# A change to a kernel

A Trainium2 kernel in raw Bass. Each change is traced through the code before it is run; then its result is given, and at the end why.

## The inputs

From the reference program:

~~~python
kernel_name = 'mk_audio_tower_d1_tok_audfeat256_r4_088b6a'
~~~

The reference program's inputs, by name, type and shape:

~~~text
x: float32 [16, 4, 375]
L0_tok_conv_w: float32 [9, 4, 4, 3]
L0_tok_conv_b: float32 [9, 4]
L0_tok_bn_gamma: float32 [9, 4]
L0_tok_bn_beta: float32 [9, 4]
L0_tok_bn_mean: float32 [9, 4]
L0_tok_bn_var: float32 [9, 4]
L0_tok_out_w: float32 [64, 4, 1]
L0_tok_out_b: float32 [64]
L0_attn_ln_gamma: float32 [64]
L0_attn_ln_beta: float32 [64]
L0_attn_W_qkv: float32 [768, 64]
L0_attn_W_gate: float32 [256, 64]
L0_attn_b_gate: float32 [256]
L0_attn_W_final: float32 [64, 256]
L0_attn_b_final: float32 [64]
L0_ffn_weight: float32 [1, 8, 64, 64]
L0_ffn_proj_w: float32 [8, 64]
L0_ffn_proj_b: float32 [8]
L0_ffn_scale: float32 [1, 1, 64]
~~~

## The kernel

This version passes the check below. Parts that the changes do not touch are left out, as marked.

~~~python
from contextlib import ExitStack
import concourse.bass as bass
from concourse import mybir
F32 = mybir.dt.float32
F16 = mybir.dt.float16
ALU = mybir.AluOpType
ACT = mybir.ActivationFunctionType
AX = mybir.AxisListType
B, CH, N = 16, 4, 375
BLOCKS, TAPS = 9, 3
C = 64
HEADS, D = 8, 32
INNER = HEADS * D
TP, TT = 125, 3
TPAD = TP + 1
HG = 2
E, PATTERNS = 8, 256
PAIRS = C // 2
LOOKS = PAIRS // 2
EPS = 1e-5
SCALE = float(D) ** -0.5
BASE = 256.0
ROUND = 1.5 * 2.0 ** 23
BC = B * CH
CUT = 188
GROUPS = HG * TT
NEG = -1
PLAN = [
    [["tokT", "R3", "look0"], ["q0", "k0", "sum"]],
    [["q1", "k1"], ["final", "look1", "look2"]],
    [["gate0", "look3"], ["gate1", "look4", "v01"]],
    [["v2", "look5", "R0", "look6"], ["sgnT", "look7", "look8"]],
    [["look9", "R1", "look10"], ["logit", "look11", "look12"]],
    [["one0", "look13", "R2"], ["one1", "look14", "look15"]],
]
STAGE = {"tokT": "P", "q0": "P", "q1": "P", "k0": "P", "k1": "P", "gate0": "P", "gate1": "P",
         "v01": "P", "v2": "P", "final": "F", "sgnT": "F", "logit": "F", "one0": "F", "one1": "F",
         "R0": "X", "R1": "X", "R2": "X", "R3": "Y", "sum": "Y"}
STAGE.update({f"look{i}": "X" for i in range(LOOKS)})
FREED_BY_ACT = {"gate0", "gate1", "sgnT", "one0", "one1", "v01", "v2"}
def uses_of(stages):
    return [n for g in PLAN for h in g for n in h if STAGE[n] in stages and n[0] != "R"]
class Ring:
    def __init__(self, stages, used, by_act, by_dve, even, before):
        self.names, self.used, self.by_act, self.by_dve, self.even = uses_of(stages), used, by_act, by_dve, even
        self.before = before
    def bank(self, name):
        return (self.names.index(name) + self.even) % 2
    def filled(self, name):
        return self.used + self.names.index(name) + 1
    def freed(self, name):
        i = self.names.index(name)
        act = name in FREED_BY_ACT
        n = sum((x in FREED_BY_ACT) == act for x in self.names[:i + 1])
        return (self.by_act if act else self.by_dve) + n
    def previous(self, name):
        i = self.names.index(name)
# ... lines 58 to 69 left out
        later = self.before[self.before.index(p) + 1:]
        n = sum((x in FREED_BY_ACT) == act for x in later)
        return act, (self.by_act if act else self.by_dve) - n
def build(nc, x, conv_w, conv_p, out_w, ln_g, ln_b, w_in, gate_b, w_fin, fin_b, experts, proj_w, proj_b,
          scale, c_ident, c_sel, c_sum, c_pat, c_score, c_bias, out):
    with ExitStack() as ctx:
        def sb(name, shape, dt=F32):
            return ctx.enter_context(nc.sbuf_tensor(name, shape, dt))
        def psum(name, shape, dt=F32):
            return ctx.enter_context(nc.psum_tensor(name, shape, dt))
        def sem(name):
            return ctx.enter_context(nc.semaphore(name))
        scores = psum("scores", [128, 2, 2, 512])
        attend = psum("attend", [128, 512])
        packed = psum("packed", [128, 512])
        work = psum("work", [128, 2, 512])
# ... lines 86 to 116 left out
        H = sb("H", [TP, B, TT, C])
# ... lines 118 to 121 left out
        table = sb("table", [128, 2, PAIRS * C], F16)
# ... lines 123 to 127 left out
        stack = [sb(f"stack{i}", [128, 2, 4, HG, N], F16) for i in range(2)]
        vv = [sb(f"vv{i}", [TP, TT, INNER]) for i in range(2)]
        gate = [sb(f"gate{i}", [128, HG, N]) for i in range(2)]
        mx = sb("mx", [TP, 2, 4])
        probs = sb("probs", [TP, 2, 4, N])
        rs = sb("rs", [TP, 2, 4])
        ri = sb("ri", [TP, 2, 4])
        vn = sb("vn", [TP, 2, 4, D])
        att = sb("att", [128, HG, N])
        x3 = [sb(f"x3_{i}", [TP, TT, C]) for i in range(2)]
        c3 = sb("c3", [TP, TT, C])
        q3 = sb("q3", [TP, TT, C])
        z3 = sb("z3", [TP, TT, C])
        st3 = sb("st3", [TP, 4, TT])
        zsg = sb("zsg", [TP, 2, TT, 2, C], F16)
        zxT = [sb(f"zxT{i}", [128, 2, N], F16) for i in range(2)]
        bits = sb("bits", [E, N], F16)
        onehot = [sb(f"onehot{i}", [128, 2, N], F16) for i in range(2)]
        prod = sb("prod", [128, 8, N], F16)
        pk = sb("pk", [128, N])
        dig = sb("dig", [TP, TT, PAIRS])
        yy = sb("yy", [TP, TT, PAIRS, 2])
        yo = sb("yo", [TP, TT, C])
        ld_conv, ld_x, ld_ow, ld_ex, ld_w, ld_c = (sem(n) for n in ("ld_conv", "ld_x", "ld_ow", "ld_ex", "ld_w", "ld_c"))
        consts_set = sem("consts_set")
        ones_set = sem("ones_set")
        bn_ready = sem("bn_ready")
        conv_done = sem("conv_done")
        relu_lo, relu_hi = sem("relu_lo"), sem("relu_hi")
        shifted = sem("shifted")
# ... lines 158 to 164 left out
        work_full, work_act, work_dve = sem("work_full"), sem("work_act"), sem("work_dve")
        zn_ready, pool_link, dve_link = sem("zn_ready"), sem("pool_link"), sem("dve_link")
        high_ready, stacked = sem("high_ready"), sem("stacked")
        scored, max_ready, exp_done = sem("scored"), sem("max_ready"), sem("exp_done")
        sum_inverse, v_ready, av_done, gated = sem("sum_inverse"), sem("v_ready"), sem("av_done"), sem("gated")
# ... lines 170 to 176 left out
        STEPS = B + 3
        LOOP0, LOOP1 = 4, 14
        def stages(s):
            on = {"P": 0 <= s + 1 < B, "F": 0 <= s - 1 < B, "X": 0 <= s - 2 < B, "Y": 0 <= s - 3 < B}
            return "".join(k for k in on if on[k])
# ... lines 182 to 184 left out
        def run_steps(eng, step):
            used = by_act = by_dve = 0
            before = []
            s = -1
            while s < STEPS:
                st = stages(s)
                names = uses_of(st)
                if s == LOOP0:
                    turns = (LOOP1 - LOOP0) // 2
                    with eng.Fori(0, turns) as j:
                        for k in range(2):
                            ring = Ring(st, j * (2 * len(full)) + (used + k * len(full)),
                                        j * (2 * per_act) + (by_act + k * per_act),
                                        j * (2 * per_dve) + (by_dve + k * per_dve),
                                        (used + k * len(full)) % 2, before[-2:] if k == 0 else names[-2:])
                            step(j * 2 + (s + k), (s + k) % 2, st + "A", ring)
                    used, by_act, by_dve = (used + 2 * turns * len(full), by_act + 2 * turns * per_act,
                                            by_dve + 2 * turns * per_dve)
                    s = LOOP1
                else:
                    step(s, s % 2, st + ("A" if 0 <= s < B else ""),
                         Ring(st, used, by_act, by_dve, used % 2, before[-2:]))
                    used += len(names)
                    by_act += sum(n in FREED_BY_ACT for n in names)
                    by_dve += sum(n not in FREED_BY_ACT for n in names)
                    s += 1
                before = before + names
        def transposed_tiles(bank):
            return work[:, bank, :].bitcast(F16)[:, 0:2 * TT * TPAD].rearrange("p (i n) -> p i n", n=TPAD)[:, :, 0:TP]
        def geq(eng, semaphore, count):
            if not isinstance(count, int) or count > 0:
                eng.wait_ge(semaphore, count)
        @block.sync
        def _(sp):
            sp.dma_start(xa[0][0:BC, :], x).then_inc(ld_x, 16)
            sp.dma_start(cw[:], conv_w).then_inc(ld_conv, 16)
            sp.dma_start(cp[:], conv_p).then_inc(ld_conv, 16)
            sp.dma_start(pat[:], c_pat).then_inc(ld_ex, 16)
            sp.dma_start(ex[:], experts).then_inc(ld_ex, 16)
            sp.dma_start(ow[:], out_w).then_inc(ld_ow, 16)
            for r in range(2):
                sp.dma_start(w32[C * r:C * r + C, :], w_in).then_inc(ld_w, 16)
                sp.dma_start(pw32[C * r:C * r + C, :], proj_w).then_inc(ld_w, 16)
            sp.dma_start(wf[:], w_fin).then_inc(ld_w, 16)
            sp.dma_start(gb[:], gate_b).then_inc(ld_w, 16)
            for dst, src in ((ident, c_ident), (sel, c_sel), (sums, c_sum), (score, c_score), (sbias, c_bias),
                             (pb, proj_b)):
                sp.dma_start(dst[:], src).then_inc(ld_c, 16)
            for dst, src in ((lng, ln_g), (lnb, ln_b), (finb, fin_b), (scl, scale)):
                sp.dma_start(dst[:], src.partition_broadcast(TP)).then_inc(ld_c, 16)
            def step(s, par, st, ring):
                if "Y" in st:
                    dst = out[s - 3:s - 2] if isinstance(s, int) else out[bass.ds(sp.snap(s - 3), 1)]
                    sp.wait_ge(y_ready, s - 3 + 1)
                    sp.dma_start(dst.rearrange("o (p t) c -> (o p) t c", t=TT), yo[:]).then_inc(stored, 16)
                if "P" in st:
                    b = s + 1
                    sp.wait_ge(work_dve, ring.freed("k1"))
                    geq(sp, stacked, 256 * b)
                    for r in range(4):
                        qi, ki = r // 2, 2 + r % 2
                        for h in range(4):
                            sp.dma_start(stack[1 - par][D * r:D * r + D, :, h, :, :],
                                         qk[D * h:D * h + D, qi:ki + 1:ki - qi, :, :]).then_inc(stacked, 16)
            run_steps(sp, step)
            sp.wait_ge(stored, 16 * B)
        @block.tensor
        def _(pe):
            def table_mm(i):
                bank = (attend, packed)[i % 2]
                if i == 0:
                    pe.wait_ge(ld_ex, 32)
                if i >= 2:
                    pe.wait_ge(sg_ready, i - 1)
                hp, dg, ch = i // 8, i // 4 % 2, i % 4
                pe.matmul(bank[:], pat[:, 128 * hp:128 * hp + 128], ex[:, dg, 512 * ch:512 * ch + 512],
                          start=True, stop=True).then_inc(tab_done, 1)
            pe.wait_ge(ld_conv, 32)
            pe.wait_ge(ld_x, 16)
            for n in range(BLOCKS):
# ... lines 265 to 269 left out
                for t in range(TAPS):
                    for c in range(2):
# ... lines 272 to 275 left out
                        mm = pe.matmul(scores[BC * c:BC * c + BC, n % 2, 0, lo - cuts[c][0]:hi - cuts[c][0]],
                                       cw[:, n * TAPS + k, :], cur[0:BC, lo - sh:hi - sh],
                                       start=(t == 0), stop=(t == len(spans[c]) - 1), skip_group_check=True)
                mm.then_inc(conv_done, 1)
                table_mm(n)
            pe.wait_ge(x_ready, BLOCKS)
            pe.wait_ge(ones_set, 2)
            pe.wait_ge(ld_ow, 16)
            for i in range(2 * TT):
# ... lines 285 to 287 left out
                pe.matmul(scores[0:TP, i % 4 // 2, i % 2, :], xa[BLOCKS % 2][:, t:N:TT], ow[:, 512 * bh:512 * bh + 512],
                          start=True, stop=True).then_inc(h_done, 1)
            for i in range(BLOCKS, 16):
                table_mm(i)
# ... lines 292 to 296 left out
            def step(s, par, st, ring):
                nxt = 1 - par
                def open_bank(name):
                    prev = ring.previous(name)
                    if prev:
                        pe.wait_ge(work_act if prev[0] else work_dve, prev[1])
                    return work[:, ring.bank(name), :]
                def tokT():
                    pe.wait_ge(zn_ready, s + 2)
                    o = open_bank("tokT").bitcast(F16)
                    for i in range(2):
                        for t in range(TT):
                            mm = pe.transpose(o[:, TPAD * (TT * i + t):TPAD * (TT * i + t) + TP],
                                              zsp[nxt][:, i, t, :, :].rearrange("p a c -> p (a c)"), ident[0:TP, 0:TP])
                    mm.then_inc(work_full, 1)
                def feature_major(name, col, src):
                    if name == "q0":
                        pe.wait_ge(work_dve, ring.freed("tokT"))
                    o = open_bank(name)
                    pe.matmul(o[:, 0:N], wh[:, col:col + 128], znT[:, src, :], start=True, stop=False)
                    pe.matmul(o[:, 0:N], wl[:, col:col + 128], znT[:, src, :], start=False, stop=True).then_inc(work_full, 1)
                def token_major(name, tiles):
                    o = open_bank(name)
                    for j, t in enumerate(tiles):
                        for w in (wh, wl):
                            mm = pe.matmul(o[0:TP, INNER * j:INNER * j + INNER], znT[:, 1, TP * t:TP * t + TP],
                                           w[:, 2 * INNER:3 * INNER], start=(w is wh), stop=(w is wl))
                    mm.then_inc(work_full, 1)
                def final():
                    pe.wait_ge(gated, 2 * (s - 1) + 2)
                    o = open_bank("final")
                    for t in range(TT):
                        for g in range(HG):
                            mm = pe.matmul(o[0:TP, C * t:C * t + C], att[:, g, TP * t:TP * t + TP], wfh[:, g, :],
                                           start=(g == 0), stop=(g == HG - 1))
                    mm.then_inc(work_full, 1)
                def sgnT():
                    pe.wait_ge(split_ready, s)
                    pe.wait_ge(sign_ready, s)
                    o = open_bank("sgnT").bitcast(F16)
                    for i in range(2):
                        for t in range(TT):
                            mm = pe.transpose(o[:, TPAD * (TT * i + t):TPAD * (TT * i + t) + TP],
                                              zsg[:, i, t, :, :].rearrange("p a c -> p (a c)"), ident[0:TP, 0:TP])
                    mm.then_inc(work_full, 1)
                def logit():
                    pe.wait_ge(work_act, ring.freed("sgnT"))
                    o = open_bank("logit")
                    pe.matmul(o[0:E, 0:N], pwh[:], zxT[nxt][:, 0, :], start=True, stop=False)
                    pe.matmul(o[0:E, 0:N], pwl[:], zxT[nxt][:, 0, :], start=False, stop=True).then_inc(work_full, 1)
                def one(i):
                    if i == 0:
                        pe.wait_ge(work_dve, ring.freed("logit"))
                    o = open_bank(f"one{i}")
                    pe.matmul(o[:, 0:N], score[:, 128 * i:128 * i + 128], bits[:], start=True,
                              stop=True).then_inc(work_full, 1)
                def look(r):
                    o = open_bank(f"look{r}")
                    pe.matmul(o[:, 0:N], table[:, 0, 128 * r:128 * r + 128], onehot[par][:, 0, :], start=True, stop=False)
                    pe.matmul(o[:, 0:N], table[:, 1, 128 * r:128 * r + 128], onehot[par][:, 1, :], start=False,
                              stop=True).then_inc(work_full, 1)
                def reduce(q, b):
                    if q == 0:
                        geq(pe, pk_copied, b)
                    if q < 3:
                        pe.wait_ge(work_dve, ring.freed(f"look{4 * q + 3}"))
                    for c in range(4):
                        r = 4 * q + c
                        mm = pe.matmul(packed[32 * c:32 * c + 32, 0:N], sel[:, r, :], prod[:, r % 8, :],
                                       start=(q == 0), stop=(q == 3), skip_group_check=True)
                    mm.then_inc(reduced, 1)
                def total():
                    pe.wait_ge(pk_copied, s - 2)
                    o = open_bank("sum")
                    for t in range(TT):
                        mm = pe.matmul(o[0:TP, PAIRS * t:PAIRS * t + PAIRS], pk[:, TP * t:TP * t + TP], sums[:],
                                       start=True, stop=True)
                    mm.then_inc(work_full, 1)
                def last_reduce():
                    pe.wait_ge(work_dve, ring.by_dve)
                    reduce(3, s - 3)
                def sum_queries(b, g, slot):
                    pe.wait_ge(v_ready, 6 * b + g + 1)
                    if g % TT == 0:
                        geq(pe, gated, 2 * b + g // TT)
                    for h in range(4):
                        mm = pe.matmul(attend[32 * h:32 * h + 32, 0:N], vn[:, slot, h, :], probs[:, slot, h, :],
                                       start=(g % TT == 0), stop=(g % TT == TT - 1), skip_group_check=True)
                    mm.then_inc(av_done, 1)
                todo = {"tokT": tokT, "q0": lambda: feature_major("q0", 0, 1), "q1": lambda: feature_major("q1", 128, 1),
                        "k0": lambda: feature_major("k0", INNER, 1), "k1": lambda: feature_major("k1", INNER + 128, 1),
                        "gate0": lambda: feature_major("gate0", 3 * INNER, 0),
                        "gate1": lambda: feature_major("gate1", 3 * INNER + 128, 0),
                        "v01": lambda: token_major("v01", (0, 1)), "v2": lambda: token_major("v2", (2,)),
                        "final": final, "sgnT": sgnT, "logit": logit, "one0": lambda: one(0), "one1": lambda: one(1),
                        "R0": lambda: reduce(0, s - 2), "R1": lambda: reduce(1, s - 2), "R2": lambda: reduce(2, s - 2),
                        "R3": last_reduce, "sum": total}
                for r in range(LOOKS):
                    todo[f"look{r}"] = lambda r=r: look(r)
                if "A" in st:
                    pe.wait_ge(stacked, 256 * (s + 1))
                for g in range(GROUPS):
                    hg, t = g // TT, g % TT
                    for p in range(2):
                        if "A" in st:
                            geq(pe, exp_done, 24 * s + 4 * (g - 1) + 2 * p + 2)
                            for h in range(2):
                                mm = pe.matmul(scores[0:TP, p, h, 0:N], stack[par][:, 0, 2 * p + h, hg, TP * t:TP * t + TP],
                                               stack[par][:, 1, 2 * p + h, hg, :], start=True, stop=True)
                            mm.then_inc(scored, 1)
                        for name in PLAN[g][p]:
                            if STAGE[name] in st:
                                todo[name]()
                        if p == 1:
                            if g == 0 and "F" in st:
                                sum_queries(s - 1, 5, 1)
                            if g > 0 and "A" in st:
                                sum_queries(s, g - 1, (g - 1) % 2)
            run_steps(pe, step)
        @block.scalar
        def _(act):
            def table_sign(i):
                act.wait_ge(tab_done, i + 1)
                hp, dg, ch = i // 8, i // 4 % 2, i % 4
                act.activation(sg[:, hp, dg, 512 * ch:512 * ch + 512], (attend, packed)[i % 2][:],
                               ACT.Sign).then_inc(sg_ready, 1)
            act.wait_ge(ld_conv, 32)
            for n in range(BLOCKS):
                act.wait_ge(conv_done, n + 1)
                act.activation(hr[:, CUT:N], scores[BC:2 * BC, n % 2, 0, 0:N - CUT], ACT.Relu,
                               bias=cp[BC:2 * BC, 0, n:n + 1]).then_inc(relu_hi, 1)
                table_sign(n)
            for i in range(1, 2 * TT, 2):
# ... lines 430 to 440 left out
            def step(s, par, st, ring):
                nxt = 1 - par
                def high(i):
                    name = ("q0", "q1", "k0", "k1")[i]
                    if name == "q0":
                        geq(act, stacked, 256 * (s + 1))
                    act.wait_ge(work_full, ring.filled(name))
                    act.activation(qk[:, 2 * (i // 2), i % 2, :], work[:, ring.bank(name), 0:N], ACT.Copy,
                                   scale=(-SCALE if i < 2 else 1.0)).then_inc(high_ready, 1)
                def gates(i):
                    name = f"gate{i}"
                    if i == 0:
                        geq(act, gated, 2 * s)
                    act.wait_ge(work_full, ring.filled(name))
                    act.activation(gate[nxt][:, i, :], work[:, ring.bank(name), 0:N], ACT.Tanh, bias=gbh[:, i:i + 1],
                                   scale=0.5).then_inc(work_act, 1)
                def values(name, t, n):
                    if name == "v01":
                        geq(act, v_ready, 6 * s)
                    act.wait_ge(work_full, ring.filled(name))
                    act.activation(vv[nxt][:, t:t + n, :].rearrange("p t c -> p (t c)"),
                                   work[0:TP, ring.bank(name), 0:INNER * n], ACT.Copy).then_inc(work_act, 1)
                def sign():
                    act.wait_ge(cen_ready, s)
                    for r in range(2):
                        a = act.activation(zsg[:, 1, :, r, :], c3[:], ACT.Sign)
                    a.then_inc(sign_ready, 1)
                def transposed():
                    act.wait_ge(work_full, ring.filled("sgnT"))
                    act.activation(zxT[nxt][:].rearrange("p a (t n) -> p (a t) n", t=TT),
                                   transposed_tiles(ring.bank("sgnT")), ACT.Copy).then_inc(work_act, 1)
                def one(i):
                    name = f"one{i}"
                    act.wait_ge(work_full, ring.filled(name))
                    act.activation(onehot[nxt][:, i, :], work[:, ring.bank(name), 0:N], ACT.Relu,
                                   bias=sbias[:, i:i + 1]).then_inc(work_act, 1)
                def copy_packed():
                    act.wait_ge(reduced, 4 * (s - 3) + 4)
                    act.activation(pk[:], packed[:, 0:N], ACT.Copy).then_inc(pk_copied, 1)
                todo = {"q0": lambda: high(0), "q1": lambda: high(1), "k0": lambda: high(2), "k1": lambda: high(3),
                        "gate0": lambda: gates(0), "gate1": lambda: gates(1), "v01": lambda: values("v01", 0, 2),
                        "v2": lambda: values("v2", 2, 1), "sgnT": transposed, "one0": lambda: one(0),
                        "one1": lambda: one(1), "R3": copy_packed}
                for g in range(GROUPS):
                    for p in range(2):
                        if "A" in st:
                            act.wait_ge(max_ready, 12 * s + 2 * g + p + 1)
                            if p == 0:
                                geq(act, av_done, 6 * s + g - 1)
                            for h in range(2):
                                i = 2 * p + h
                                act.activation(probs[:, g % 2, i, :], scores[0:TP, p, h, 0:N], ACT.Exp, scale=-1.0,
                                               bias=mx[:, g % 2, i:i + 1],
                                               accum_out=rs[:, g % 2, i:i + 1]).then_inc(exp_done, 1)
                        for name in PLAN[g][p]:
                            if STAGE[name] in st and name in todo:
                                todo[name]()
                        if g == 2 and p == 0 and "F" in st:
                            sign()
            run_steps(act, step)
        @block.vector
        def _(dve):
            link = [0]
            def then(ins):
                link[0] += 1
                ins.then_inc(dve_link, 1)
                dve.wait_ge(dve_link, link[0])
            for i in range(2):
                dve.memset(xa[i][BC:BC + 1, :], 1.0).then_inc(ones_set, 1)
            dve.wait_ge(ld_conv, 32)
            for n in range(BLOCKS):
                cur, new = xa[n % 2], xa[(n + 1) % 2]
                dve.wait_ge(conv_done, n + 1)
                dve.tensor_scalar(hr[:, 0:CUT], scores[0:BC, n % 2, 0, 0:CUT], cp[0:BC, 0, n:n + 1], 0.0,
                                  ALU.add, ALU.max).then_inc(relu_lo, 1)
                dve.wait_ge(relu_lo, n + 1)
                dve.wait_ge(relu_hi, n + 1)
                dve.wait_ge(shifted, n + 1)
                dve.scalar_tensor_tensor(new[0:BC, :], hr[:], bn_s[:, n:n + 1], xt[:], ALU.mult, ALU.add).then_inc(x_ready, 1)
            for i in range(0, 2 * TT, 2):
                t, bh = i // 2, i % 2
                dve.wait_ge(h_done, i + 1)
                dve.tensor_copy(H[:, 8 * bh:8 * bh + 8, t, :],
                                scores[0:TP, i % 4 // 2, 0, :].rearrange("p (b c) -> p b c", c=C)).then_inc(h_copied_v, 1)
            dve.wait_ge(h_copied_v, TT)
            dve.wait_ge(h_copied_a, TT)
            s1, v1, m1 = stat[:, 0], stat[:, 1], stat[:, 4]
            dve.tensor_reduce(s1, H[:], AX.X, ALU.add).then_inc(ln_v, 1)
            dve.wait_ge(ln_v, 1)
            dve.scalar_tensor_tensor(cen[:].rearrange("p b t c -> p (b t) c"),
# ... lines 531 to 538 left out
            dve.wait_ge(ln_a, 1)
            dve.tensor_reduce(v1, sq[:], AX.X, ALU.add).then_inc(ln_v, 1)
            dve.wait_ge(sg_ready, 16)
            dve.scalar_tensor_tensor(table[:], sg[:, :, 1, :], BASE, sg[:, :, 0, :], ALU.mult, ALU.add).then_inc(tab_ready, 1)
            dve.wait_ge(ld_c, 160)
            def step(s, par, st, ring):
                nxt = 1 - par
                def tokT():
                    dve.wait_ge(work_full, ring.filled("tokT"))
                    dve.tensor_copy(znT[:].rearrange("p a (t n) -> p (a t) n", t=TT),
                                    transposed_tiles(ring.bank("tokT"))).then_inc(work_dve, 1)
                def low(i):
                    name = ("q0", "q1", "k0", "k1")[i]
                    dve.wait_ge(high_ready, 4 * (s + 1) + (1, 3, 2, 4)[i])
                    dve.scalar_tensor_tensor(qk[:, 2 * (i // 2) + 1, i % 2, :], work[:, ring.bank(name), 0:N],
                                             (-SCALE if i < 2 else 1.0), qk[:, 2 * (i // 2), i % 2, :], ALU.mult,
                                             ALU.subtract).then_inc(work_dve, 1)
                def final():
                    dve.wait_ge(work_full, ring.filled("final"))
                    if "Y" in st or "X" in st:
                        geq(dve, y_ready, s - 2)
                    hz = H[:, bass.ds(s - 1, 1)] if not isinstance(s, int) else H[:, s - 1:s]
                    xr = x3[nxt][:].rearrange("p t c -> p (t c)")
                    dve.tensor_tensor(xr, work[0:TP, ring.bank("final"), 0:TT * C],
                                      hz.rearrange("p o t c -> p (o t c)"), ALU.add).then_inc(work_dve, 1)
                    dve.wait_ge(work_dve, ring.freed("final"))
                    dve.tensor_reduce(st3[:, 0], x3[nxt][:], AX.X, ALU.add).then_inc(cen_sum, 1)
                    dve.wait_ge(cen_sum, s)
                    dve.scalar_tensor_tensor(c3[:], st3[:, 0].unsqueeze(2).to_broadcast([TP, TT, C]), -1.0 / C, x3[nxt][:],
                                             ALU.mult, ALU.add).then_inc(cen_ready, 1)
                def variance():
                    dve.wait_ge(sq_ready, s)
                    dve.tensor_reduce(st3[:, 1], q3[:], AX.X, ALU.add).then_inc(var_ready, 1)
                    dve.wait_ge(var_ready, 2 * (s - 1) + 1)
                    dve.tensor_scalar(st3[:, 2], st3[:, 1], 1.0 / C, EPS, ALU.mult, ALU.add).then_inc(var_ready, 1)
                def logit():
                    dve.wait_ge(work_full, ring.filled("logit"))
                    dve.tensor_scalar(bits[:], work[0:E, ring.bank("logit"), 0:N], pb[:], 0.0, ALU.add,
                                      ALU.is_gt).then_inc(work_dve, 1)
                def look(r):
                    name = f"look{r}"
                    dve.wait_ge(work_full, ring.filled(name))
                    if r % 4 == 0:
                        geq(dve, reduced, 4 * (s - 2) + r // 4 - 1)
                    dve.tensor_tensor(prod[:, r % 8, :], work[:, ring.bank(name), 0:N], zxT[par][:, 1, :],
                                      ALU.mult).then_inc(work_dve, 1)
                def unpack():
                    dve.wait_ge(work_full, ring.filled("sum"))
                    geq(dve, y_ready, s - 3)
                    o = work[0:TP, ring.bank("sum"), 0:TT * PAIRS].rearrange("p (t c) -> p t c", t=TT)
                    dve.tensor_scalar(dig[:], o, 1.0 / BASE, ROUND, ALU.mult, ALU.add).then_inc(digits, 1)
                    dve.wait_ge(digits, 2 * (s - 3) + 1)
                    dve.tensor_scalar(yy[:, :, :, 1], dig[:], -ROUND, None, ALU.add).then_inc(digits, 1)
                    dve.wait_ge(digits, 2 * (s - 3) + 2)
                    dve.scalar_tensor_tensor(yy[:, :, :, 0], yy[:, :, :, 1], -BASE, o, ALU.mult, ALU.add).then_inc(work_dve, 1)
                todo = {"tokT": tokT, "q0": lambda: low(0), "q1": lambda: low(1), "k0": lambda: low(2),
                        "k1": lambda: low(3), "final": final, "logit": logit, "sum": unpack}
                for r in range(LOOKS):
                    todo[f"look{r}"] = lambda r=r: look(r)
                def inverse(b, slot, g):
                    dve.wait_ge(exp_done, 24 * b + 4 * g + 4)
                    dve.reciprocal(ri[:, slot, :], rs[:, slot, :]).then_inc(sum_inverse, 1)
                def apply_gate(b, hg, which):
                    dve.wait_ge(av_done, 6 * b + TT * hg + TT)
                    dve.scalar_tensor_tensor(att[:, hg, :], gate[which][:, hg, :], 1.0, attend[:, 0:N], ALU.add,
                                             ALU.mult).then_inc(gated, 1)
                for g in range(GROUPS):
                    for p in range(2):
                        if "A" in st:
                            dve.wait_ge(scored, 12 * s + 2 * g + p + 1)
                            dve.tensor_reduce(mx[:, g % 2, 2 * p:2 * p + 2], scores[0:TP, p, :, 0:N], AX.X,
                                              ALU.min).then_inc(max_ready, 1)
                        if p == 0:
                            if g == 0 and "F" in st:
                                inverse(s - 1, 1, 5)
                            if g > 0 and "A" in st:
                                inverse(s, (g - 1) % 2, g - 1)
                        for name in PLAN[g][p]:
                            if STAGE[name] in st and name in todo:
                                todo[name]()
                        if g == 0 and p == 1 and "F" in st:
                            apply_gate(s - 1, 1, nxt)
                        if g == 3 and p == 1 and "A" in st:
                            apply_gate(s, 0, par)
                        if g == 2 and p == 0 and "F" in st:
                            variance()
            run_steps(dve, step)
        @block.gpsimd
        def _(pool):
            link = [0]
            pool.memset(half[:], -0.5).then_inc(consts_set, 1)
            pool.wait_ge(consts_set, 1)
            pool.wait_ge(ld_conv, 32)
            pool.tensor_scalar(bn_s[:], cp[0:BC, 4, :], EPS, None, ALU.add).then_inc(bn_ready, 1)
            pool.wait_ge(bn_ready, 1)
            pool.tensor_tensor(bn_t[:], bn_s[:], half[0:BC, 0:BLOCKS], ALU.pow).then_inc(bn_ready, 1)
            pool.wait_ge(bn_ready, 2)
            pool.tensor_tensor(bn_s[:], bn_t[:], cp[0:BC, 1, :], ALU.mult).then_inc(bn_ready, 1)
# ... lines 637 to 647 left out
            def chain(ins):
                link[0] += 1
                ins.then_inc(ln_p, 1)
                pool.wait_ge(ln_p, link[0])
# ... lines 652 to 658 left out
            pool.wait_ge(ld_c, 160)
            def normalise(b, par):
                def one_b(a):
                    return a[:, bass.ds(b, 1)] if not isinstance(b, int) else a[:, b:b + 1]
                def wide(v):
                    return v.rearrange("p o t -> p (o t)").unsqueeze(2).to_broadcast([TP, TT, C])
                def rows(v):
                    return v[:].unsqueeze(1).to_broadcast([TP, TT, C])
                zt, nt = zn[:, 0], zn[:, 1]
                high = [zsp[par][:, i, :, 0, :] for i in range(2)]
                low = [zsp[par][:, i, :, 1, :] for i in range(2)]
                hb = one_b(H).rearrange("p o t c -> p (o t) c")
                k = 9 * b
                geq(pool, pool_link, k)
                geq(pool, zn_ready, b)
                def nxt(ins, i):
                    ins.then_inc(pool_link, 1)
                    pool.wait_ge(pool_link, k + i)
                cb, r1b = one_b(cen).rearrange("p o t c -> p (o t) c"), wide(one_b(stat[:, 2]))
                pool.tensor_tensor(high[0], cb, r1b, ALU.mult).then_inc(pool_link, 1)
                nxt(pool.tensor_tensor(zt, cb, r1b, ALU.mult), 2)
                nxt(pool.tensor_tensor(tmp[:], zt, wide(one_b(stat[:, 3])), ALU.mult), 3)
                nxt(pool.tensor_tensor(nt, tmp[:], rows(lng), ALU.mult), 4)
                pool.tensor_tensor(high[1], nt, rows(lnb), ALU.add).then_inc(pool_link, 1)
                pool.tensor_tensor(tmp[:], zt, rows(finb), ALU.add).then_inc(pool_link, 1)
                nxt(pool.tensor_tensor(nt, nt, rows(lnb), ALU.add), 7)
                pool.tensor_tensor(hb, hb, tmp[:], ALU.add).then_inc(pool_link, 1)
                pool.tensor_tensor(low[0], zt, high[0], ALU.subtract).then_inc(pool_link, 1)
                pool.tensor_tensor(low[1], nt, high[1], ALU.subtract).then_inc(zn_ready, 1)
            normalise(0, 0)
            def step(s, par, st, ring):
                nxt = 1 - par
                def scale_values(b, g, slot, which):
                    pool.wait_ge(sum_inverse, 6 * b + g + 1)
                    geq(pool, av_done, 6 * b + g - 1)
                    hg, t = g // TT, g % TT
                    pool.tensor_tensor(vn[:, slot], vv[which][:, t, 128 * hg:128 * hg + 128].rearrange("p (h d) -> p h d", d=D),
                                       ri[:, slot, :].unsqueeze(2).to_broadcast([TP, 4, D]), ALU.mult).then_inc(v_ready, 1)
                def square():
                    pool.wait_ge(cen_ready, s)
                    pool.tensor_tensor(q3[:], c3[:], c3[:], ALU.mult).then_inc(sq_ready, 1)
                def norm3():
                    k = 3 * (s - 1)
                    pool.wait_ge(var_ready, 2 * s)
                    geq(pool, split_ready, s - 1)
                    pool.tensor_tensor(st3[:, 3], st3[:, 2], half[0:TP, 0:TT], ALU.pow).then_inc(norm_link, 1)
                    pool.wait_ge(norm_link, k + 1)
                    wide = st3[:, 3].unsqueeze(2).to_broadcast([TP, TT, C])
                    pool.tensor_tensor(zsg[:, 0, :, 0, :], c3[:], wide, ALU.mult).then_inc(norm_link, 1)
                    pool.tensor_tensor(z3[:], c3[:], wide, ALU.mult).then_inc(norm_link, 1)
                    pool.wait_ge(norm_link, k + 3)
                    pool.tensor_tensor(zsg[:, 0, :, 1, :], z3[:], zsg[:, 0, :, 0, :], ALU.subtract).then_inc(split_ready, 1)
                def output():
                    pool.wait_ge(work_dve, ring.freed("sum"))
                    geq(pool, stored, 16 * (s - 3))
                    y3 = yy[:].rearrange("p t c g -> p t (c g)")
                    pool.tensor_tensor(yo[:], y3, scl[:].unsqueeze(1).to_broadcast([TP, TT, C]), ALU.mult).then_inc(out_link, 1)
                    pool.wait_ge(out_link, s - 2)
                    pool.tensor_tensor(yo[:], yo[:], x3[nxt][:], ALU.add).then_inc(y_ready, 1)
                if "F" in st:
                    scale_values(s - 1, 5, 1, nxt)
                if "Y" in st:
                    output()
                if "A" in st:
                    scale_values(s, 0, 0, par)
                if "F" in st:
                    square()
                if "A" in st:
                    scale_values(s, 1, 1, par)
                if "F" in st:
                    norm3()
                if "A" in st:
                    scale_values(s, 2, 0, par)
                if not isinstance(s, int) or s + 2 < B:
                    normalise(s + 2, par)
                if "A" in st:
                    for g in range(3, 5):
                        scale_values(s, g, g % 2, par)
            run_steps(pool, step)
_ORDER = ["x", "conv_w", "conv_p", "out_w", "ln_g", "ln_b", "w_in", "gate_b", "w_fin", "fin_b", "experts",
          "proj_w", "proj_b", "scale", "c_ident", "c_sel", "c_sum", "c_pat", "c_score", "c_bias"]
def kernel(**a):
    import numpy as np
    import concourse.bacc as bacc
    from concourse.bass_utils import run_bass_kernel_spmd
    f = {k: np.ascontiguousarray(v) for k, v in a.items()}
    z = lambda *s: np.zeros(s, np.float32)
    conv = z(BC, BLOCKS * TAPS, BC)
    ow = z(BC + 1, B * C)
    cwt = f["L0_tok_conv_w"].transpose(2, 0, 3, 1).reshape(CH, BLOCKS * TAPS, CH)
# ... lines 749 to 752 left out
    par = np.stack([f["L0_tok_conv_b"], f["L0_tok_bn_gamma"], f["L0_tok_bn_beta"], f["L0_tok_bn_mean"],
                    f["L0_tok_bn_var"]])
    cp = np.ascontiguousarray(np.tile(par.transpose(2, 0, 1), (2 * B, 1, 1)))
# ... lines 756 to 762 left out
    sums = np.tile(np.eye(PAIRS, dtype=np.float32), (4, 1))
    bit = ((np.arange(PATTERNS)[None, :] >> np.arange(E)[:, None]) & 1).astype(np.float32)
    score = (2 * (2 * bit - 1)).astype(np.float16)
    bias = (-(2 * bit - 1).sum(0) - (E - 1)).reshape(2, 128).T
# ... lines 767 to 776 left out
    for name in _ORDER:
        v = np.ascontiguousarray(given[name])
        arrays[f"in_{name}"] = v
        args.append(nc.dram_tensor(f"in_{name}", v.shape, mybir.dt.from_np(v.dtype), kind="ExternalInput").ap())
    args.append(nc.dram_tensor("out_0", (B, N, C), F32, kind="ExternalOutput").ap())
# ... lines 782 to 785 left out
~~~

## The check

Each version is built for the chip and then run in the instruction-level simulator with its race detector on. The run must end, and the outputs must be finite and agree with the reference within bounds. A version can fail by a data race, a semaphore race, a deadlock, NaN or inf, wrong values, a read of memory that it has not written, or a refusal by the build. The simulator fills memory that was never written with NaN and refuses most reads of bytes that still belong to an earlier tile.

## Change 1, to the kernel above

~~~diff
--- before.py
+++ after.py
@@ -24,22 +24,33 @@
 BC = B * CH
 CUT = 188
 GROUPS = HG * TT
-NEG = -1
+ACT_LATER, DVE_LATER = 0, 1
+SIGN_AT, VAR_AT, GATE_AT = 4, 5, 2
 PLAN = [
-    [["tokT", "R3", "look0"], ["q0", "k0", "sum"]],
-    [["q1", "k1"], ["final", "look1", "look2"]],
-    [["gate0", "look3"], ["gate1", "look4", "v01"]],
-    [["v2", "look5", "R0", "look6"], ["sgnT", "look7", "look8"]],
-    [["look9", "R1", "look10"], ["logit", "look11", "look12"]],
-    [["one0", "look13", "R2"], ["one1", "look14", "look15"]],
+    ["R3", "tokT", "one0", "one1"], ["q0", "k0", "look0"],
+    ["q1", "k1", "look1"], ["final", "sum", "look2"],
+    ["gate0", "look3", "R0"], ["look4", "gate1", "look5"],
+    ["v01", "look6", "look7"], ["R1", "v2", "look8"],
+    ["sgnT", "look9", "look10"], ["look11", "look12", "R2"],
+    ["logit", "look13"], ["look14", "look15"],
 ]
+HALVES = len(PLAN)
 STAGE = {"tokT": "P", "q0": "P", "q1": "P", "k0": "P", "k1": "P", "gate0": "P", "gate1": "P",
-         "v01": "P", "v2": "P", "final": "F", "sgnT": "F", "logit": "F", "one0": "F", "one1": "F",
+         "v01": "P", "v2": "P", "final": "F", "sgnT": "F", "logit": "F", "one0": "X", "one1": "X",
          "R0": "X", "R1": "X", "R2": "X", "R3": "Y", "sum": "Y"}
 STAGE.update({f"look{i}": "X" for i in range(LOOKS)})
 FREED_BY_ACT = {"gate0", "gate1", "sgnT", "one0", "one1", "v01", "v2"}
 def uses_of(stages):
-    return [n for g in PLAN for h in g for n in h if STAGE[n] in stages and n[0] != "R"]
+    return [n for row in PLAN for n in row if STAGE[n] in stages and n[0] != "R"]
+def rows_later(todo, stages, later):
+    rows = [[] for _ in PLAN]
+    at = 0
+    for h, row in enumerate(PLAN):
+        for n in row:
+            if STAGE[n] in stages and n in todo:
+                at = max(at, min(h + later(n), HALVES - 1))
+                rows[at].append(n)
+    return rows
 class Ring:
     def __init__(self, stages, used, by_act, by_dve, even, before):
         self.names, self.used, self.by_act, self.by_dve, self.even = uses_of(stages), used, by_act, by_dve, even
@@ -142,7 +153,7 @@
         zsg = sb("zsg", [TP, 2, TT, 2, C], F16)
         zxT = [sb(f"zxT{i}", [128, 2, N], F16) for i in range(2)]
         bits = sb("bits", [E, N], F16)
-        onehot = [sb(f"onehot{i}", [128, 2, N], F16) for i in range(2)]
+        onehot = sb("onehot", [128, 2, N], F16)
         prod = sb("prod", [128, 8, N], F16)
         pk = sb("pk", [128, N])
         dig = sb("dig", [TP, TT, PAIRS])
@@ -346,14 +357,16 @@
                     pe.matmul(o[0:E, 0:N], pwl[:], zxT[nxt][:, 0, :], start=False, stop=True).then_inc(work_full, 1)
                 def one(i):
                     if i == 0:
-                        pe.wait_ge(work_dve, ring.freed("logit"))
+                        pe.wait_ge(work_dve, ring.by_dve)
                     o = open_bank(f"one{i}")
                     pe.matmul(o[:, 0:N], score[:, 128 * i:128 * i + 128], bits[:], start=True,
                               stop=True).then_inc(work_full, 1)
                 def look(r):
+                    if r == 0:
+                        pe.wait_ge(work_act, ring.freed("one1"))
                     o = open_bank(f"look{r}")
-                    pe.matmul(o[:, 0:N], table[:, 0, 128 * r:128 * r + 128], onehot[par][:, 0, :], start=True, stop=False)
-                    pe.matmul(o[:, 0:N], table[:, 1, 128 * r:128 * r + 128], onehot[par][:, 1, :], start=False,
+                    pe.matmul(o[:, 0:N], table[:, 0, 128 * r:128 * r + 128], onehot[:, 0, :], start=True, stop=False)
+                    pe.matmul(o[:, 0:N], table[:, 1, 128 * r:128 * r + 128], onehot[:, 1, :], start=False,
                               stop=True).then_inc(work_full, 1)
                 def reduce(q, b):
                     if q == 0:
@@ -393,25 +406,26 @@
                         "R3": last_reduce, "sum": total}
                 for r in range(LOOKS):
                     todo[f"look{r}"] = lambda r=r: look(r)
-                if "A" in st:
-                    pe.wait_ge(stacked, 256 * (s + 1))
-                for g in range(GROUPS):
-                    hg, t = g // TT, g % TT
-                    for p in range(2):
-                        if "A" in st:
-                            geq(pe, exp_done, 24 * s + 4 * (g - 1) + 2 * p + 2)
-                            for h in range(2):
-                                mm = pe.matmul(scores[0:TP, p, h, 0:N], stack[par][:, 0, 2 * p + h, hg, TP * t:TP * t + TP],
-                                               stack[par][:, 1, 2 * p + h, hg, :], start=True, stop=True)
-                            mm.then_inc(scored, 1)
-                        for name in PLAN[g][p]:
-                            if STAGE[name] in st:
-                                todo[name]()
-                        if p == 1:
-                            if g == 0 and "F" in st:
-                                sum_queries(s - 1, 5, 1)
-                            if g > 0 and "A" in st:
-                                sum_queries(s, g - 1, (g - 1) % 2)
+                def scores_of(of, h, slots):
+                    geq(pe, exp_done, 2 * (12 * of + h) - 2)
+                    hg, t, p = h // 2 // TT, h // 2 % TT, h % 2
+                    for i in range(2):
+                        mm = pe.matmul(scores[0:TP, p, i, 0:N], slots[:, 0, 2 * p + i, hg, TP * t:TP * t + TP],
+                                       slots[:, 1, 2 * p + i, hg, :], start=True, stop=True)
+                    mm.then_inc(scored, 1)
+                for h in range(HALVES):
+                    if h == 1 and "F" in st:
+                        sum_queries(s - 1, 5, 1)
+                    if h > 1 and h % 2 == 1 and "A" in st:
+                        sum_queries(s, h // 2 - 1, (h // 2 - 1) % 2)
+                    if h < HALVES - 1 and "A" in st:
+                        scores_of(s, h + 1, stack[par])
+                    if h == HALVES - 1 and "P" in st:
+                        pe.wait_ge(stacked, 256 * (s + 2))
+                        scores_of(s + 1, 0, stack[nxt])
+                    for name in PLAN[h]:
+                        if STAGE[name] in st:
+                            todo[name]()
             run_steps(pe, step)
         @block.scalar
         def _(act):
@@ -472,7 +486,7 @@
                 def one(i):
                     name = f"one{i}"
                     act.wait_ge(work_full, ring.filled(name))
-                    act.activation(onehot[nxt][:, i, :], work[:, ring.bank(name), 0:N], ACT.Relu,
+                    act.activation(onehot[:, i, :], work[:, ring.bank(name), 0:N], ACT.Relu,
                                    bias=sbias[:, i:i + 1]).then_inc(work_act, 1)
                 def copy_packed():
                     act.wait_ge(reduced, 4 * (s - 3) + 4)
@@ -481,22 +495,21 @@
                         "gate0": lambda: gates(0), "gate1": lambda: gates(1), "v01": lambda: values("v01", 0, 2),
                         "v2": lambda: values("v2", 2, 1), "sgnT": transposed, "one0": lambda: one(0),
                         "one1": lambda: one(1), "R3": copy_packed}
-                for g in range(GROUPS):
-                    for p in range(2):
-                        if "A" in st:
-                            act.wait_ge(max_ready, 12 * s + 2 * g + p + 1)
-                            if p == 0:
-                                geq(act, av_done, 6 * s + g - 1)
-                            for h in range(2):
-                                i = 2 * p + h
-                                act.activation(probs[:, g % 2, i, :], scores[0:TP, p, h, 0:N], ACT.Exp, scale=-1.0,
-                                               bias=mx[:, g % 2, i:i + 1],
-                                               accum_out=rs[:, g % 2, i:i + 1]).then_inc(exp_done, 1)
-                        for name in PLAN[g][p]:
-                            if STAGE[name] in st and name in todo:
-                                todo[name]()
-                        if g == 2 and p == 0 and "F" in st:
-                            sign()
+                rows = rows_later(todo, st, lambda n: ACT_LATER)
+                for h in range(HALVES):
+                    g, p = h // 2, h % 2
+                    if "A" in st:
+                        act.wait_ge(max_ready, 12 * s + h + 1)
+                        if p == 0:
+                            geq(act, av_done, 6 * s + g - 1)
+                        for i in (2 * p, 2 * p + 1):
+                            act.activation(probs[:, g % 2, i, :], scores[0:TP, p, i % 2, 0:N], ACT.Exp, scale=-1.0,
+                                           bias=mx[:, g % 2, i:i + 1],
+                                           accum_out=rs[:, g % 2, i:i + 1]).then_inc(exp_done, 1)
+                    for name in rows[h]:
+                        todo[name]()
+                    if h == SIGN_AT and "F" in st:
+                        sign()
             run_steps(act, step)
         @block.vector
         def _(dve):
@@ -602,26 +615,25 @@
                     dve.wait_ge(av_done, 6 * b + TT * hg + TT)
                     dve.scalar_tensor_tensor(att[:, hg, :], gate[which][:, hg, :], 1.0, attend[:, 0:N], ALU.add,
                                              ALU.mult).then_inc(gated, 1)
-                for g in range(GROUPS):
-                    for p in range(2):
-                        if "A" in st:
-                            dve.wait_ge(scored, 12 * s + 2 * g + p + 1)
-                            dve.tensor_reduce(mx[:, g % 2, 2 * p:2 * p + 2], scores[0:TP, p, :, 0:N], AX.X,
-                                              ALU.min).then_inc(max_ready, 1)
-                        if p == 0:
-                            if g == 0 and "F" in st:
-                                inverse(s - 1, 1, 5)
-                            if g > 0 and "A" in st:
-                                inverse(s, (g - 1) % 2, g - 1)
-                        for name in PLAN[g][p]:
-                            if STAGE[name] in st and name in todo:
-                                todo[name]()
-                        if g == 0 and p == 1 and "F" in st:
-                            apply_gate(s - 1, 1, nxt)
-                        if g == 3 and p == 1 and "A" in st:
-                            apply_gate(s, 0, par)
-                        if g == 2 and p == 0 and "F" in st:
-                            variance()
+                rows = rows_later(todo, st, lambda n: DVE_LATER)
+                for h in range(HALVES):
+                    g, p = h // 2, h % 2
+                    if "A" in st:
+                        dve.wait_ge(scored, 12 * s + h + 1)
+                        dve.tensor_reduce(mx[:, g % 2, 2 * p:2 * p + 2], scores[0:TP, p, :, 0:N], AX.X,
+                                          ALU.min).then_inc(max_ready, 1)
+                    if h == 0 and "F" in st:
+                        inverse(s - 1, 1, 5)
+                    if h > 0 and p == 0 and "A" in st:
+                        inverse(s, (g - 1) % 2, g - 1)
+                    if h == GATE_AT and "F" in st:
+                        apply_gate(s - 1, 1, nxt)
+                    if h == GATE_AT + 6 and "A" in st:
+                        apply_gate(s, 0, par)
+                    for name in rows[h]:
+                        todo[name]()
+                    if h == VAR_AT and "F" in st:
+                        variance()
             run_steps(dve, step)
         @block.gpsimd
         def _(pool):
~~~

### Trace

1. The hunks, in order.
 - Constants: `NEG` goes; `ACT_LATER`, `DVE_LATER` = 0, 1 and `SIGN_AT, VAR_AT, GATE_AT` = 4, 5, 2 come.
 - `PLAN` becomes 12 flat rows. `one0`/`one1` move to row 0 and to stage X. `sum` moves to row 3, behind `final`.
 - `uses_of` flattens one level; `rows_later` is new.
 - `onehot` becomes one SBUF buffer.
 - PE `one(0)` waits `work_dve` at `ring.by_dve`; `look(0)` waits `work_act` at `freed("one1")`.
 - PE loop: scores run one half ahead, `sum_queries` comes before the row, and the `stacked` wait moves to half 11.
 - ACT loop and `one` target: per half, `sign` after row 4.
 - DVE loop: per half, gates at 2 and 8 before the row, variance after row 5.

2. Ring arithmetic. A full step has P 9, F 3, X 18, Y 1 = 31 uses, with 6 rows of two lists giving 12 rows. `rows_later` keeps PLAN order. With ACT_LATER = 0 ACT stays in its own rows. DVE_LATER = 1, so a DVE item of row h runs at half h+1, or at 11 for row 11. The DVE order is tokT, q0, k0, look0, q1, k1, look1, final, sum, look2. That matches the order `freed` counts, so the counts stay consistent.

3. Does `bits` survive until the next step? DVE `logit` of step s writes batch s-1. PE `one` in step s+1 reads it after `pe.wait_ge(work_dve, ring.by_dve)`, which covers every DVE release of earlier steps. The next overwrite waits `work_full` at `filled("logit")`, behind both `one` matmuls. The Trainium skill's PSUM page states that matmuls complete in program order. Closed.

4. Is the single `onehot` safe? ACT writes it after `filled("one0")`, which PE reaches only after look15 of the previous step. PE `look(0)` waits `freed("one1")` = by_act + 2, as one0 and one1 are the first two ACT releases. Closed.

5. Score prefetch. At s = -1, par is 1 and nxt is 0. SP fills `stack[0]`, PE waits `stacked` 256 and writes half 0 of batch 0 from `stack[nxt]`. Step 0 reads `stack[0]`. At s = 14 the wait is 4096 for batch 15. Step 15 has no P and stops at half 11. The bank guard for global half H is exp_done ≥ 2H-2, i.e. halves 0..H-2 done; H-2 is the last user of bank pair p. Closed.

6. Attention chain for a middle half. DVE at half 2g-2 runs `inverse(g-2)`, PE at 2g-1 runs `sum_queries(g-2)`, and ACT at 2g waits av_done 6s+g-1. `apply_gate(s,0)` at half 8 needs av_done 6s+3, given by `sum_queries(s,2)` at PE half 7. PE half 9 then waits gated 2s+1. This chain has no cycle by itself, as long as Pool gets to its `scale_values` calls.

7. With DVE one half late, is a PE wait before the DVE's own progress? PE row 1 `q0` waits freed("tokT"), which DVE does at half 1 after reduce 1. Half 1 was scored at PE half 0. PE row 0 `one1` waits the previous step's last release, done by DVE at half 11. PE row 1 `look0` waits q0's release at DVE half 2, needing scored 2, which PE issues at half 1 before the row. PE row 2 `k1` waits look0's release, also at DVE half 2, but that half first runs `apply_gate(s-1,1)`, waiting av_done 6(s-1)+6 from `sum_queries(s-1,5,1)` at the start of PE half 1. That is already issued. Closed for s ≤ 2.

8. Pool order in a step with Y. The order is `scale_values(s-1,5,1,nxt)`, `output()`, then `scale_values(s,0,0,par)`. `output()` starts with `pool.wait_ge(work_dve, ring.freed("sum"))`. First Y step: s = 3, where all of P, F, X, Y, A are on. Does PE reach `sum` without Pool's later work? `sum` is now in row 3. At half 3 PE first executes `if h > 1 and h % 2 == 1 and "A" in st: sum_queries(s, h // 2 - 1, ...)`, i.e. `sum_queries(3, 0, 0)`, which waits `v_ready` ≥ 6·3+0+1 = 19.

9. Who brings v_ready to 19? Batches 0..2 give 18; the last of them is `scale_values(2,5,...)` at the start of Pool step 3. The 19th is `scale_values(3,0,0,par)`, placed after `output()`. `output()` needs the release of `sum`: names up to it freed by DVE are tokT, q0, k0, look0, q1, k1, look1, final, sum, so by_dve + 9. DVE cannot release `sum` before PE fills it in row 3, behind the v_ready wait. The cycle is PE v_ready 19 → Pool `output` → DVE `sum` → PE row 3. It does not depend on timing. In the previous PLAN `sum` stood in group 0, and `sum_queries(s,0)` came after group 1's rows, so it did not exist.

10. A second check of the same move: DVE `final` at s = 3 does `geq(dve, y_ready, s - 2)`, i.e. y_ready ≥ 1. The only printed increment is the end of `output()` for batch 0, in step 3, again behind `sum`. The DVE order has `final` before `sum`, so DVE would also wait on its own later instruction. At s = 2 the count is 0 and no wait is emitted. Two independent cycles therefore exist at s = 3.

11. Does anything fail before s = 3? `sign` at ACT half 4 waits cen_ready s. DVE `final` runs at half 4, after reduce 4 scored at PE half 3, and `variance` at half 5 waits Pool's square, which runs before `scale_values(s,1)`. PE needs that value only at half 5. `zsg`, `c3` and `att` are rewritten only behind a PE `final` or an `av_done` that follows their last reads. `prod` slots: look8 waits reduced 4b+1 from R0 in row 4, and look12 waits 4b+2 from R1 in row 7. No unordered access shows in steps -1 to 2. SBUF only shrinks, and no new operand type appears. Part of `Ring.previous` is left out; the two cycles do not rest on it.

12. Weighing. The handoffs of `bits`, `onehot` and the prefetched scores are ordered. Moving `sum` behind `final` and behind `sum_queries(s,0)` closes two waiting cycles that are certain at the first step with stage Y. The forecast is that the run stops making progress in step 3, with PE on `v_ready` and Pool on `work_dve`.

Verdict before the run: it deadlocks (chance of passing: 3 in 100).

### Result

The version deadlocked.

~~~text
DeadlockException: Deadlock detected!
simulate(): machine quiescent with 9 timeline(s) still parked — deadlock:
  Core 0: DVE waits for PE, PE waits for PL, PL waits for DVE.
  The program has branches, so an instruction said to be still to come may never run.
  Core 0: DVE is stuck at I-3472 (TensorReduce, kernel.py:623): scored (Sem134) is 40 and must be >= 41. PE I-892 (Matmult, kernel.py:413) would add 1, but comes 6 instructions after I-885, where PE is stuck; 55 more instructions would add to it.
  Core 0: PE is stuck at I-885 (EventSemaphore, just before kernel.py:396): v_ready (Sem138) is 18 and must be >= 19. PL I-4546 (TensorTensor, kernel.py:707) would add 1, but comes 3 instructions after I-4541, where PL is stuck; 29 more instructions would add to it.
  Core 0: PL is stuck at I-4541 (TensorTensor, kernel.py:727): work_dve (Sem128) is 47 and must be >= 49. DVE I-3477 (TensorTensor, kernel.py:575) would add 1, but comes 3 instructions after I-3472, where DVE is stuck; 144 more instructions would add to it.
  Core 0: SP is stuck at I-146 (DMACopy, kernel.py:250): y_ready (Sem153) is 0 and must be >= 1. PL I-4543 (TensorTensor, kernel.py:729) would add 1, but comes 1 instruction after I-4541, where PL is stuck; 7 more instructions would add to it.
  Core 0: ACT is stuck at I-2659 (EventSemaphore, just before kernel.py:506): max_ready (Sem
~~~

## Trying a fix

Step 9 found this cycle: PE needs `v_ready` 19, Pool needs `work_dve` 49 in `output()`, and DVE stands at 47, its `scored` 41 behind PE. Step 10's wait lies behind it. `sum` must precede both `final` and PE half 3; row 2 supplies both.

~~~diff
--- before.py
+++ after.py
@@ -29,5 +29,5 @@
 PLAN = [
     ["R3", "tokT", "one0", "one1"], ["q0", "k0", "look0"],
-    ["q1", "k1", "look1"], ["final", "sum", "look2"],
+    ["q1", "k1", "sum", "look1"], ["final", "look2"],
     ["gate0", "look3", "R0"], ["look4", "gate1", "look5"],
     ["v01", "look6", "look7"], ["R1", "v2", "look8"],
~~~

PE now fills `sum` before `sum_queries(s, 0)`. DVE releases it at half 3, whose scores PE issues at half 2, so Pool can finish `output()` before `final` needs `y_ready`. The step keeps 31 ring uses, and `freed` follows the new order. `sum` opens behind `q1`, also released at half 3. The main risk is a fault hidden in later steps or in the partly unprinted `previous`; the traced handoffs make a pass likely. Chance of passing: 88 in 100.

The patched version passed the check.

The pass confirms that the one moved entry opens both waiting cycles in the simulator; the patched version was not run on a chip. It cures the fault and keeps the change except the place of `sum` behind `final`, which gives up one row of distance from the `pk` copy. "`sum` must precede both `final` and PE half 3" is too strong as to half 3: `scale_values(s, 0, 0, par)` ahead of `output()` would also open the first cycle (not run). The second cycle would stay, as `final` would still wait for `y_ready` ahead of `sum` on DVE.

## Why change 1 failed

The rule comes from the code: an engine's queue stops at an unmet wait, so that wait must not depend on anything behind it on its own queue, even by way of other engines. Before the change, `sum` stood ahead of both `sum_queries(s, 0, 0)` and `final`. These are plain unmet semaphore waits, so a chip would hang; the Trainium skill's page on debugging hangs lists unsatisfiable semaphore waits as a cause.

The trace in hindsight. The forecast was right, and steps 8 and 9 decided it. Step 7 is false in "PE row 0 `one1` waits the previous step's last release": that is one0, through `ring.by_dve`. one1 is two uses after tokT, so by bank alternation it waits for tokT's release at DVE half 1, which is scored before PE's row 0; nothing jams there. `Ring.previous` is partly left out, so this likely holds but rests on the alternation. Step 10's second cycle is real by the code but was not reached, as DVE stopped at half 4's `scored`; the patched version lacks it, since `sum` precedes `final`. The run getting to step 3 agrees with step 11's finding of no earlier stop, and the patched version's pass agrees with steps 3 to 6.

To carry over. When a software-pipelined plan is reordered, take each combination of stages that occurs, the first step with all of them on included, and for each moved item check that no wait now ahead of it on its own queue can be met only by work that depends on that item, directly or through other engines.
